# A change to a kernel

A Trainium2 kernel in raw Bass. Each change is traced through the code before it is run; then its result is given, and at the end why.

## The inputs

From the reference program:

~~~python
kernel_name = 'mk_decoder_postln_d1_seqx_r8_7aa371'
~~~

The reference program's inputs, by name, type and shape:

~~~text
x: float32 [2, 256, 256]
ctx_512: float32 [2, 512, 64]
L0_attn_Wq_down: float32 [64, 256]
L0_attn_bq_down: float32 [64]
L0_attn_Wkv_down: float32 [64, 256]
L0_attn_bkv_down: float32 [64]
L0_attn_Wq_up: float32 [128, 64]
L0_attn_bq_up: float32 [128]
L0_attn_Wk_up: float32 [128, 64]
L0_attn_bk_up: float32 [128]
L0_attn_Wv_up: float32 [256, 64]
L0_attn_bv_up: float32 [256]
L0_attn_Wo: float32 [256, 256]
L0_attn_bo: float32 [256]
L0_xattn_Wq: float32 [2048, 256]
L0_xattn_w_kc_q: float32 [16, 128, 192]
L0_xattn_w_kc_kv: float32 [16, 128, 64]
L0_xattn_W_qr: float32 [16, 192, 64]
L0_xattn_W_kr: float32 [16, 64, 64]
L0_xattn_Wo: float32 [256, 2048]
L0_ffn_gate: float32 [8, 256]
L0_ffn_expert_bias: float32 [8]
L0_ffn_w1: float32 [8, 128, 256]
L0_ffn_w2: float32 [8, 256, 128]
L0_ffn_w3: float32 [8, 128, 256]
L0_ffn_shared_w1: float32 [128, 256]
L0_ffn_shared_w2: float32 [256, 128]
L0_ffn_shared_w3: float32 [128, 256]
~~~

## The kernel

This version passes the check below. Parts that the changes do not touch are left out, as marked.

~~~python
from contextlib import ExitStack
import concourse.bass as bass
from concourse import mybir
F32 = mybir.dt.float32
F32R = mybir.dt.float32r
BF16 = mybir.dt.bfloat16
ACT = mybir.ActivationFunctionType
ALU = mybir.AluOpType
AX = mybir.AxisListType
P = 128
D = 256
T = 512
NT = T // P
SEQ = 256
NH = 16
HD = 16
NQUAD = NH // 4
NPAIR = NH // 2
LK = 512
DC = 64
NKC = LK // P
NE = 8
EPS = 1e-5
KROWS = 3 * HD
NUNIT = 2 * NPAIR
NGRP = 2 * NQUAD
ALAG = 2
LAG = 2
NQ = 2 * LAG + 1
def decoder_layer(nc, x, ctx, Wq_down, bq_down, Wkv_down, bkv_down, Wq_up, bq_up, Wk_up, bk_up, Wv_up,
# ... lines 31 to 33 left out
    with stack:
        def sb(name, shape, dt=F32, scope=stack):
            return scope.enter_context(nc.sbuf_tensor(name, shape, dt))
        def sem(name):
            return stack.enter_context(nc.semaphore(name))
        cx = ExitStack()
        rs = sb("rs", [P, T], scope=cx)
        wos_nat = sb("wos_nat", [P, 2, D], scope=cx)
        lat = sb("lat", [P, T], scope=cx)
        rtmp = sb("rtmp", [P, 2, T], scope=cx)
# ... lines 44 to 49 left out
        cx.close()
        probs = sb("probs", [P, 2, NKC, 512])
        ident = sb("ident", [P, P])
        identb = sb("identb", [P, P], BF16)
# ... lines 54 to 59 stand in the diff
        xT = x1T
        M_sb = sb("M_sb", [P, 2, NPAIR, P])
# ... lines 62 to 68 stand in the diff
        rstd = sb("rstd", [P, 3, NT, 2])
        early = ExitStack()
        ca = ExitStack()
        dense = sb("dense", [P, 2, 2, T], scope=ca)
        dhi = sb("dhi", [P, 2, 2, T], F32R, scope=ca)
        dlo = sb("dlo", [P, 2, 2, T], F32R, scope=ca)
        rc = sb("rc", [P, T], scope=ca)
        ca.close()
# ... lines 77 to 86 stand in the diff
        wq = sb("wq", [P, NH, D], scope=early)
        wcq = sb("wcq", [P, NH, 192], scope=early)
        wqr0 = sb("wqr0", [P, NH, DC], scope=early)
# ... lines 90 to 95 stand in the diff
        wkr = sb("wkr", [P, NPAIR, P], scope=early)
        bo_row = sb("bo_row", [P, D], scope=early)
        bv_row = sb("bv_row", [P, D], scope=early)
        bias_d = sb("bias_d", [P, 1], scope=early)
        bias_u = sb("bias_u", [P, 4], scope=early)
        mneg = sb("mneg", [P, 2, 2, 4], scope=early)
        mhi = sb("mhi", [P, 2, 2, 4], F32R, scope=early)
        msplit = sb("msplit", [P, 2, 2, 4, 2], scope=early)
        mT = sb("mT", [8, 2, SEQ], F32R, scope=early)
        kv_raw = sb("kv_raw", [P, 2 * NKC, DC], scope=early)
        kvc_sb = sb("kvc_sb", [P, NKC, DC], scope=early)
        kvs_sb = sb("kvs_sb", [P, NKC, DC], scope=early)
        kv_tmp = sb("kv_tmp", [P, 2 * NKC, DC], scope=early)
        early.close()
        late = ExitStack()
        ctxn = sb("ctxn", [P, NPAIR, T], scope=late)
        x2 = sb("x2", [P, NT, D], scope=late)
        x2T = sb("x2T", [P, 2, T], scope=late)
        y = sb("y", [P, NT, D], scope=late)
        xe = sb("xe", [P, 2, NE, 2, SEQ], BF16, scope=late)
        xs = sb("xs", [P, 4, 2, D], BF16, scope=late)
        sil = sb("sil", [P, 2, SEQ], scope=late)
        hid = sb("hid", [P, 2, SEQ], BF16, scope=late)
# ... lines 119 to 125 stand in the diff
        psums = sb("psums", [P, 2, 512], scope=late)
        xrcp = sb("xrcp", [P, 2, SEQ], scope=late)
        w1n = sb("w1n", [P, NE, D], BF16, scope=late)
        w3n = sb("w3n", [P, NE, D], BF16, scope=late)
        w2n = sb("w2n", [P, 2, NE, P], BF16, scope=late)
        w13T = sb("w13T", [P, NE, 2, 2, P], BF16, scope=late)
        sw13n = sb("sw13n", [P, 2, D], scope=late)
        sw2n = sb("sw2n", [P, 2, P], scope=late)
        sw13T = sb("sw13T", [P, 2, 2, P], scope=late)
        sw2T = sb("sw2T", [P, D], scope=late)
        gate_n = sb("gate_n", [NE, D], scope=late)
        gateT = sb("gateT", [P, 2, NE], scope=late)
        ebias = sb("ebias", [P, NE], scope=late)
        before = sb("before", [P, NE, NE], scope=late)
        gexp = sb("gexp", [P, NT, NE], scope=late)
        gsc = sb("gsc", [P, 4, NT, NE], scope=late)
        cmp = sb("cmp", [P, 2, NT, NE, NE], scope=late)
        late.close()
        ps = stack.enter_context(nc.psum_tensor("ps", [P, 8, 512], F32))
# ... lines 145 to 148 left out
        ld_bias = sem("ld_bias")
        ld_rope = sem("ld_rope")
        ld_rows = sem("ld_rows")
        ld_kv = sem("ld_kv")
        ld_wkr = sem("ld_wkr")
# ... lines 154 to 160 stand in the diff
        wd_ps = sem("wd_ps")
        wd_sb = sem("wd_sb")
# ... lines 163 to 172 left out
        half_sb = sem("half_sb")
        rot_tmp = sem("rot_tmp")
# ... lines 175 to 177 left out
        v_init = sem("v_init")
        hi_sb = sem("hi_sb")
        lo_sb = sem("lo_sb")
        scratch_w = [sem(f"scratch_w{h}") for h in range(2)]
        stack_ld = [sem(f"stack_ld{h}") for h in range(2)]
# ... lines 183 to 186 left out
        mT_ps = sem("mT_ps")
        mT_sb = sem("mT_sb")
        m_ld = [sem(f"m_ld{i}") for i in range(NGRP)]
# ... lines 190 to 203 left out
        WoT_out = sem("WoT_out")
        U_ps = sem("U_ps")
        U_out = sem("U_out")
        kv_rot = sem("kv_rot")
        kvT_ps = sem("kvT_ps")
        kvT_sb = sem("kvT_sb")
# ... lines 210 to 228 left out
        xm_sb = sem("xm_sb")
# ... lines 230 to 250 left out
        up_done = sem("up_done")
        sil_sb = sem("sil_sb")
# ... lines 253 to 259 stand in the diff
        @block.sync
        def _(sp):
            sp.dma_start(x_nat[:], x_rows).then_inc(ld_x, 16)
            sp.dma_start(wd_nat[0:DC, :], Wkv_down).then_inc(ld_down, 16)
            sp.dma_start(wd_nat[DC:P, :], Wq_down).then_inc(ld_down, 16)
# ... lines 265 to 273 stand in the diff
            sp.dma_start(wkr[DC:P, :, DC:P], kr[1]).then_inc(ld_wkr, 16)
            sp.dma_start(wqr0[:], W_qr[:, 0:P, :].rearrange("h q r -> q h r")).then_inc(ld_wqr, 16)
            qr = W_qr[:, P:192, :].rearrange("(p two) q r -> two q p r", two=2)
            sp.dma_start(wqr1[0:DC, :, :], qr[0]).then_inc(ld_wqr, 16)
            sp.dma_start(wqr1[DC:P, :, :], qr[1]).then_inc(ld_wqr, 16)
            def weights(g):
                hs = slice(4 * g, 4 * g + 4)
                sp.dma_start(wq[:, hs, :], xWq.rearrange("(h k) i -> k h i", k=P)[:, hs, :]).then_inc(ld_wg[g], 16)
                sp.dma_start(wcq[:, hs, :], w_kc_q.rearrange("h k q -> k h q")[:, hs, :]).then_inc(ld_wg[g], 16)
# ... lines 283 to 305 stand in the diff
            for i in range(NGRP):
                b, g = i // NQUAD, i % NQUAD
                sp.wait_ge(mT_sb, i + 1)
                for hh in range(4):
                    h = 4 * g + hh
                    r0 = 64 * (h % 2) + KROWS
                    sp.dma_start(QS[r0:r0 + 2, h // 2, b * SEQ:(b + 1) * SEQ].bitcast(F32),
                                 mT[2 * hh:2 * hh + 2, i % 2, :].bitcast(F32)).then_inc(m_ld[i], 16)
            sp.wait_ge(M_out, NPAIR)
            sp.wait_ge(U_out, NPAIR)
            sp.wait_ge(exp_sb, 4 * NGRP)
# ... lines 317 to 320 left out
            sp.dma_start(ebias[:], expert_bias.rearrange("(a e) -> a e", a=1).broadcast_to([P, NE])).then_inc(ld_sh, 16)
# ... lines 322 to 326 left out
        @block.gpsimd
        def _(pool):
            g = nc.gpsimd
            pool.dma_start(kv_raw[:], ctx.rearrange("b (j p) c -> p (b j) c", p=P)).then_inc(ld_kv, 16)
            pool.dma_start(kvc_sb[:], kv_c).then_inc(ld_kv, 16)
            pool.dma_start(kvs_sb[:], kv_s).then_inc(ld_kv, 16)
            g.memset(ident[:], 0.0).then_inc(consts, 1)
            pool.wait_ge(consts, 1)
# ... lines 335 to 345 stand in the diff
            g.memset(V1[:, :, :, HD:HD + 1], 1.0).then_inc(v_init, 1)
            pool.wait_ge(ld_wos, 16)
            for c in range(2):
                g.tensor_copy(WoP_nat[:, c, :, 0:HD],
                              wos_nat[:, c, :].rearrange("p (h r) -> p h r", r=HD)).then_inc(wop_pad, 1)
            g.memset(sel[:], 0.0).then_inc(consts, 1)
            pool.wait_ge(consts, 6)
            g.affine_select(out=sel[:].rearrange("p (g r) -> p g r", g=4), in_=sel[:].rearrange("p (g r) -> p g r", g=4),
                            pattern=[[-32, 4], [0, 32]], compare_op=ALU.not_equal, fill=1.0,
                            base=-HD, channel_multiplier=1).then_inc(consts, 1)
            g.tensor_copy(identb[:], ident[:]).then_inc(consts, 1)
            pool.wait_ge(ld_kv, 48)
            for b in range(2):
                bs = slice(NKC * b, NKC * b + NKC)
                H = DC // 2
                g.tensor_tensor(kv_tmp[:, bs, 0:H], kv_raw[:, bs, H:DC], kvs_sb[:, :, 0:H], ALU.mult).then_inc(kv_rot, 1)
                g.tensor_tensor(kv_tmp[:, bs, H:DC], kv_raw[:, bs, 0:H], kvs_sb[:, :, H:DC], ALU.mult).then_inc(kv_rot, 1)
                g.tensor_tensor(kv_dup[:, bs, 0, :], kv_raw[:, bs, :], kvc_sb[:], ALU.mult).then_inc(kv_rot, 1)
                pool.wait_ge(kv_rot, 5 * b + 3)
                g.tensor_tensor(kv_dup[:, bs, 0, :], kv_dup[:, bs, 0, :], kv_tmp[:, bs, :], ALU.add).then_inc(kv_rot, 1)
                pool.wait_ge(kv_rot, 5 * b + 4)
                g.tensor_copy(kv_dup[:, bs, 1, :], kv_dup[:, bs, 0, :]).then_inc(kv_rot, 1)
            pool.wait_ge(ld_rows, 32)
            pool.wait_ge(xT_ps, 2)
            for t in range(NT):
                g.tensor_tensor(x_nat[:, t, :], x_nat[:, t, :], bo_row[:], ALU.add).then_inc(xbo, 1)
# ... lines 372 to 379 left out
            pool.wait_ge(exp_sb, 4 * NGRP)
            pool.wait_ge(M_out, NPAIR)
            pool.wait_ge(U_out, NPAIR)
# ... lines 383 to 388 left out
            g.affine_select(out=before[:], in_=before[:], pattern=[[1, NE], [-1, NE]], compare_op=ALU.is_gt, fill=0.0,
                            base=0, channel_multiplier=0).then_inc(const2, 1)
            for n in range(NUNIT + LAG - 1):
                m = n - LAG
                if m >= 0:
                    s = m % 2
                    pool.wait_ge(xexp_sb, NKC * m + 2)
# ... lines 396 to 398 left out
                    for kc in range(2, NKC):
                        pool.wait_ge(xexp_sb, NKC * m + kc + 1)
# ... lines 401 to 406 left out
                if n == NPAIR + LAG + 2:
                    reciprocal_root(1, 0)
                if n == NPAIR + LAG + 3:
                    reciprocal_root(1, 1)
            reciprocal_root(1, 2)
            reciprocal_root(1, 3)
# ... lines 413 to 418 stand in the diff
                return ps[:, k, :]
            pe.wait_ge(consts, 2)
            pe.wait_ge(ld_x, 16)
            for c in range(2):
                for t in range(NT):
                    mm = pe.transpose(ps[:, c, t * P:(t + 1) * P], x_nat[:, t, c * P:(c + 1) * P], ident[:])
                mm.then_inc(xT_ps, 1)
            pe.wait_ge(ld_down, 32)
            for c in range(2):
                mm = pe.transpose(ps[:, 2, c * P:(c + 1) * P], wd_nat[:, c * P:(c + 1) * P], ident[:])
            mm.then_inc(wd_ps, 1)
            pe.wait_ge(ld_up, 48)
            pe.transpose(ps[:, 3, 0:P], wu_nat[:], ident[:])
            for c in range(2):
                mm = pe.transpose(ps[0:DC, 3, P + c * P:2 * P + c * P], wv_nat[:, c, :], ident[:])
# ... lines 434 to 441 left out
            for g in range(4):
                for c in range(2):
                    mm = pe.transpose(ps[:, 4 + g // 2, (g % 2) * D + c * P:(g % 2) * D + (c + 1) * P],
                                      WoP_nat[:, c, 4 * g:4 * g + 4, :].rearrange("p h r -> p (h r)"), ident[:])
# ... lines 446 to 448 left out
            for kq in range(2):
                rows = slice(DC * kq, DC * kq + DC)
                pe.matmul(bank(2 * kq), WuT[rows, :], lat[rows, :], start=True, stop=True).then_inc(up_ps, 1)
                for s in range(2):
                    mm = pe.matmul(ps[DC * s:DC * s + DC, 2 * kq + 1, :], WuT[rows, DC * (1 - s):DC * (1 - s) + DC],
# ... lines 454 to 459 left out
            mm.then_inc(v_ps, 1)
            pe.wait_ge(ld_wkr, 32)
# ... lines 462 to 474 stand in the diff
                n = 4 * i + j
                if n == 0:
# ... lines 477 to 483 stand in the diff
                    h = 4 * g + hp + 2 * k
                    r0 = 64 * (h % 2)
                    mm = pe.matmul(ps[:, n % 2, k * SEQ:(k + 1) * SEQ], QS[r0:r0 + KROWS, h // 2, t * P:(t + 1) * P],
                                   KS[r0:r0 + KROWS, h // 2, b * SEQ:(b + 1) * SEQ], start=True, stop=True)
# ... lines 488 to 494 stand in the diff
                mm.then_inc(mT_ps, 1)
            def attn_exp(i, j):
                b, g = i // NQUAD, i % NQUAD
                h = 4 * g + j
                n = 4 * i + j
                r0 = 64 * (h % 2)
                if j == 0:
                    pe.wait_ge(m_ld[i], 64)
                if n >= 2:
                    pe.wait_ge(exp_sb, n - 1)
                for kc in range(2):
                    mm = pe.matmul(ps[:, 2 + n % 2, kc * SEQ:(kc + 1) * SEQ],
                                   KS[r0:r0 + KROWS + 2, h // 2, b * SEQ + kc * P:b * SEQ + (kc + 1) * P],
                                   QS[r0:r0 + KROWS + 2, h // 2, b * SEQ:(b + 1) * SEQ], start=True, stop=True)
                mm.then_inc(exp_ps, 1)
            def attn_pv(i):
                b, g = i // NQUAD, i % NQUAD
# ... lines 512 to 526 left out
            def attn_proj(t, o, gs):
                pe.wait_ge(cn_sb, NQUAD * (t // 2 + 1))
# ... lines 529 to 532 left out
            def normed_T(k, src, t, bank_no):
                pe.wait_ge(norm_sb[k], t + 1)
                for c in range(2):
                    mm = pe.transpose(ps[:, bank_no, c * P:(c + 1) * P], src[:, t, c * P:(c + 1) * P], ident[:])
# ... lines 537 to 551 left out
                                   start=True, stop=True)
                mm.then_inc(C_ps, 1)
# ... lines 554 to 560 stand in the diff
                                          wo[:, c, (2 * p + k) * P:(2 * p + k + 1) * P], ident[:])
                mm.then_inc(WoT_ps, 1)
            def step_D(p):
# ... lines 564 to 566 left out
                for k in range(2):
                    o = ps[DC * k:DC * k + DC, 6, D:2 * D]
                    pe.matmul(o, wqr0[:, 2 * p + k, :], C_sb[:, k, :], start=True, stop=False)
                    mm = pe.matmul(o, wqr1[DC * k:DC * k + DC, p, :], C_sb[DC * k:DC * k + DC, 2, :], start=False, stop=True)
                mm.then_inc(D_ps, 1)
            def step_U(p):
                pe.wait_ge(WoT_out, p + 1)
                for k in range(2):
                    mm = pe.matmul(ps[DC * k:DC * k + DC, 5, 0:D], wckv[:, 2 * p + k, :], WoT_sb[:, k, :],
                                   start=True, stop=True)
                mm.then_inc(U_ps, 1)
            def step_M(p):
                pe.wait_ge(D_out, p + 1)
                pe.wait_ge(U_out, p + 1)
                for c in range(2):
                    mm = pe.matmul(ps[:, 5, D + c * P:D + (c + 1) * P], D_sb[:, c * P:(c + 1) * P], wkrT[:, p, :],
# ... lines 583 to 588 stand in the diff
                        attn_max(i, j)
                    if i >= ALAG:
                        attn_exp(i - ALAG, j)
                    if i >= ALAG + 1 and j == 0:
                        attn_pv(i - ALAG - 1)
                    if i >= ALAG + 1 and j == 2:
                        attn_sum(i - ALAG - 1)
                    if i == NGRP and j < 2:
                        if j == 0:
                            pe.wait_ge(max_sb, 4 * NGRP)
# ... lines 599 to 608 stand in the diff
                    pe.wait_ge(nT_sb[0], 2)
                    pe.wait_ge(D_out, NPAIR)
                    pe.wait_ge(M_out, NPAIR)
                if n == NPAIR:
                    pe.wait_ge(nT_sb[0], 4)
# ... lines 614 to 620 stand in the diff
            def xmax(n, r):
                b = n // NPAIR
                hh, qt = r // 2, r % 2
                u = 4 * n + r
                s = n % NQ
# ... lines 626 to 630 left out
                q = slice(qt * P, qt * P + P)
                o = bank(u % 2)
                pe.matmul(o, QA[:, s, hh, q], KA[:, b * LK:(b + 1) * LK], start=True, stop=False)
                pe.matmul(o, QB[0:DC, s, hh, q], KB[0:DC, b * LK:(b + 1) * LK],
                          start=False, stop=True).then_inc(xmax_ps, 1)
# ... lines 636 to 652 stand in the diff
                o = bank(2 + u % 2)
                pe.matmul(o, KA[:, k0:k0 + P], QA[:, s, :, :], start=True, stop=False)
                pe.matmul(o, KB[:, k0:k0 + P], QB[:, s, :, :], start=False, stop=True).then_inc(xexp_ps, 1)
            def xsum(n):
                if n == NUNIT - 1:
                    pe.wait_ge(xlast_sb, NKC - 1)
                else:
                    pe.wait_ge(xadd_sb, 3 * n + 3)
                for hh in range(2):
                    mm = pe.matmul(ps[DC * hh:DC * hh + DC, 4 + n % 2, SEQ:2 * SEQ], ones64[:],
                                   psums[:, n % 2, hh * SEQ:(hh + 1) * SEQ], start=True, stop=True)
                mm.then_inc(xsum_done, 1)
            def xpv(n, kc):
                b = n // NPAIR
                pe.wait_ge(xexp_sb, NKC * n + kc + 1)
                if kc == 0 and n >= 2:
                    pe.wait_ge(ctxn_sb, n - 1)
                for hh in range(2):
                    mm = pe.matmul(ps[DC * hh:DC * hh + DC, 4 + n % 2, 0:SEQ], kv_dup[:, NKC * b + kc, 0, :],
                                   probs[:, n % 2, kc, hh * SEQ:(hh + 1) * SEQ], start=(kc == 0), stop=(kc == NKC - 1))
# ... lines 673 to 707 left out
            def out_proj(t, p):
                o = ps[:, 7, 0:SEQ] if t < 2 else ps[:, t - 2, 0:SEQ]
                pe.wait_ge(ctxn_sb, NPAIR * (t // 2) + p + 1)
# ... lines 711 to 714 left out
                if t >= 2 and p == 0:
                    pe.wait_ge(xmax_sb, 4 * NUNIT)
                mm = pe.matmul(o, ctxn[:, p, t * P:(t + 1) * P], U_sb[:, p, :], start=(p == 0), stop=(p == NPAIR - 1))
                if p == NPAIR - 1:
# ... lines 719 to 725 left out
                                       start=(c == 0), stop=(c == 1))
                mm.then_inc(gate_ps, 1)
# ... lines 728 to 734 stand in the diff
                    pe.wait_ge(xe_sb, q - 1)
                pe.wait_ge(xs_sb, q + 1)
# ... lines 737 to 741 left out
            def up(q):
                b, e = q // (NE + 1), q % (NE + 1) - 1
                if q < 2:
                    pe.wait_ge(ctxn_sb, NUNIT - 1 + q)
# ... lines 746 to 757 left out
            def down(q):
                b, e = q // (NE + 1), q % (NE + 1) - 1
                pe.wait_ge(hid_sb, q + 1)
                if q == 0:
                    pe.wait_ge(xexp_sb, NKC * NUNIT)
# ... lines 763 to 773 left out
            for n in range(NUNIT + LAG + 1):
                for r in range(4):
# ... lines 776 to 785 left out
                    if n in (1, 2) and r >= 2:
                        if n == 1 and r == 2:
                            pe.wait_ge(mT_sb, NGRP)
                            pe.wait_ge(WoT_out, NPAIR)
# ... lines 790 to 860 left out
                    down(NE + 1 + e)
            down(2 * NE + 1)
# ... lines 863 to 878 stand in the diff
            a.activation(WuT[:], ps[:, 3, 0:P], ACT.Copy).then_inc(wu_sb, 1)
            a.activation(WvT[:], ps[0:DC, 3, P:3 * P], ACT.Copy).then_inc(wu_sb, 1)
            act.wait_ge(lat_ps, 1)
            act.wait_ge(ld_bias, 8 * 16)
            a.activation(lat[:], ps[:, 6, :], ACT.Identity, bias=bias_d[:, 0:1]).then_inc(lat_sb, 1)
            for kq in range(2):
                act.wait_ge(up_ps, 2 * kq + 1)
                a.activation(dense[:, kq, 0, :], ps[:, 2 * kq, :], ACT.Identity,
                             bias=bias_u[:, 2 * kq:2 * kq + 1]).then_inc(half_sb, 1)
                act.wait_ge(half_sb, kq + 1)
                a.activation(dhi[:, kq, 0, :], dense[:, kq, 0, :], ACT.Copy).then_inc(hi_sb, 1)
            for kq in range(2):
# ... lines 891 to 904 stand in the diff
                if j == 0 and i >= 2:
                    act.wait_ge(pv_done, i - 1)
                a.activation(probs[:, i % 2, j, :], ps[:, 2 + n % 2, :], ACT.Exp, scale=0.25).then_inc(exp_sb, 1)
            def step_C(p):
# ... lines 909 to 911 left out
                a.activation(C_sb[:].rearrange("p a b -> p (a b)"),
                             ps[:, 5:7, :].rearrange("p a b -> p (a b)")[:, 0:3 * D], ACT.Copy).then_inc(C_out, 1)
            def step_WoT(p):
# ... lines 915 to 917 left out
                a.activation(WoT_sb[:].rearrange("p a b -> p (a b)"), ps[:, 7, :], ACT.Copy).then_inc(WoT_out, 1)
            def step_D(p):
# ... lines 920 to 922 left out
                a.activation(D_sb[:], ps[:, 6, D:2 * D], ACT.Copy).then_inc(D_out, 1)
            def step_U(p):
                act.wait_ge(U_ps, p + 1)
                a.activation(U_sb[:, p, :], ps[:, 5, 0:D], ACT.Copy).then_inc(U_out, 1)
            def step_M(p):
                act.wait_ge(M_ps, p + 1)
                a.activation(M_sb[:, :, p, :], ps[:, 5, D:2 * D].rearrange("p (c m) -> p c m", c=2), ACT.Copy).then_inc(M_out, 1)
            steps = [step_C, step_WoT, step_D, step_U, step_M]
            def attn_ct(i):
                b, g = i // NQUAD, i % NQUAD
                act.wait_ge(pv_done, i + 1)
                a.activation(CT[:, g, b * SEQ:(b + 1) * SEQ], ps[:, 4, 0:SEQ], ACT.Copy).then_inc(ct_sb, 1)
            def normed_T(k, dst, t, bank_no):
# ... lines 936 to 941 stand in the diff
                        attn_exp(i - ALAG, j)
                    if i >= ALAG + 1 and j == 0:
# ... lines 944 to 956 stand in the diff
                    for hh in range(2):
                        h = slice(DC * hh, DC * hh + DC)
                        o = h if rows == 0 else slice(DC * (1 - hh), DC * (1 - hh) + DC)
                        a.activation(QA[o, n % NQ, hh, :], ps[h, 6, 0:SEQ], ACT.Copy).then_inc(qhi_sb, 1)
            def xexp(n, kc):
                u = NKC * n + kc
# ... lines 963 to 967 left out
            def expert_weights(m):
# ... lines 969 to 971 left out
                if m % 2 == 0:
                    a.activation(w13T[:, e, :, :, :].rearrange("p a b c -> p (a b c)"), o[:, 0:4 * P], ACT.Copy).then_inc(ew_sb, 1)
                else:
                    a.activation(w2T[:, e, :], o[:, 0:2 * P], ACT.Copy).then_inc(ew_sb, 1)
            def shared_weights(r):
                act.wait_ge(shw_ps, r + 1)
                if r < 2:
                    a.activation(sw13T[:, r].rearrange("p b c -> p (b c)"), ps[:, 7, 0:SEQ], ACT.Copy).then_inc(shw_sb, 1)
                elif r == 2:
                    a.activation(sw2T[:], ps[:, 7, 0:SEQ], ACT.Copy).then_inc(shw_sb, 1)
                else:
                    a.activation(gateT[:].rearrange("p a b -> p (a b)"), ps[:, 7, 0:2 * NE], ACT.Copy).then_inc(shw_sb, 1)
            def gate_exp(b, o):
                act.wait_ge(gate_ps, b + 1)
                a.activation(gexp[:, 2 * b:2 * b + 2].rearrange("p a b -> p (a b)"), o[:, 0:2 * NE], ACT.Exp,
                             scale=-1.0).then_inc(gexp_sb, 1)
            def scaled_T(q):
                act.wait_ge(xeT_ps, q + 1)
                a.activation(xe[:, q // NE, q % NE].rearrange("p c q -> p (c q)"),
                             ps[:, 6 + q % 2, 0:SEQ].bitcast(BF16), ACT.Copy).then_inc(xe_sb, 1)
            def silu(q):
                act.wait_ge(up_done, q + 1)
# ... lines 994 to 999 stand in the diff
                for r in range(4):
                    if LAG <= n < NUNIT + LAG:
                        xexp(n - LAG, r)
                    if r == 1 and n + 2 < NUNIT:
                        query_hi(n + 2)
                    if n == 0 and r == 0:
                        attn_ct(NGRP - 1)
# ... lines 1007 to 1017 left out
                        gate_exp(0, ps[:, 7, 0:SEQ])
                    if n >= NUNIT + 1:
# ... lines 1020 to 1026 stand in the diff
            normed_T(1, x2T, 3, 1)
            silu(4)
            gate_exp(1, ps[:, 0, :])
# ... lines 1030 to 1034 left out
                silu(NE + 2 + e)
                if e + 2 < NE:
                    scaled_T(NE + e + 2)
# ... lines 1038 to 1043 stand in the diff
            v.tensor_copy(WdT[:].rearrange("p a b -> p (a b)"), ps[:, 2, 0:D]).then_inc(wd_sb, 1)
            dve.wait_ge(wop_ps, 1)
            v.tensor_copy(WoPT[:].rearrange("p a b -> p (a b)"), ps[:, 4:6, :].rearrange("p a b -> p (a b)")).then_inc(wop_sb, 1)
            dve.wait_ge(ld_bias, 8 * 16)
            dve.wait_ge(ld_rope, 32)
            for kq in range(2):
                dve.wait_ge(hi_sb, kq + 1)
                v.tensor_tensor(dlo[:, kq, 0, :], dense[:, kq, 0, :], dhi[:, kq, 0, :].bitcast(F32), ALU.subtract).then_inc(lo_sb, 1)
                dve.wait_ge(up_ps, 2 * kq + 2)
                if kq == 1:
                    dve.wait_ge(rot_sb, 1)
                v.scalar_tensor_tensor(out=rtmp[:, 0, :], in0=ps[:, 2 * kq + 1, :], scalar=bias_u[:, 2 * kq + 1:2 * kq + 2],
                                       in1=rs[:], op0=ALU.add, op1=ALU.mult).then_inc(rot_tmp, 1)
                v.tensor_tensor(rtmp[:, 1, :], dense[:, kq, 0, :], rc[:], ALU.mult).then_inc(rot_tmp, 1)
                dve.wait_ge(rot_tmp, 2 * kq + 2)
                v.tensor_tensor(dense[:, kq, 1, :], rtmp[:, 0, :], rtmp[:, 1, :], ALU.add).then_inc(rot_sb, 1)
            dve.wait_ge(v_ps, 1)
            dve.wait_ge(ld_rows, 32)
# ... lines 1062 to 1068 left out
            for kq in range(2):
                dve.wait_ge(hi_sb, 2 + kq + 1)
                v.tensor_tensor(dlo[:, kq, 1, :], dense[:, kq, 1, :], dhi[:, kq, 1, :].bitcast(F32), ALU.subtract).then_inc(lo_sb, 1)
            dve.wait_ge(kvT_sb, 1)
            v.tensor_tensor(KA[DC:P, :], ps[DC:P, 0:2, :].rearrange("p a b -> p (a b)"), KA[DC:P, :].bitcast(F32),
                            ALU.subtract).then_inc(kvT_lo, 1)
            def attn_norm(i):
                b, g = i // NQUAD, i % NQUAD
                dve.wait_ge(sum_ps, i + 1)
                if i >= 1:
                    dve.wait_ge(cn_sb, i)
                v.reciprocal(rcp[:], ps[:, 4, SEQ:2 * SEQ]).then_inc(rcp_sb, 1)
                dve.wait_ge(rcp_sb, i + 1)
                c = slice(b * SEQ, (b + 1) * SEQ)
                v.tensor_tensor(CN[:, g, c], CT[:, g, c], rcp[:], ALU.mult).then_inc(cn_sb, 1)
            def norm_stats(k, t, src, base):
# ... lines 1085 to 1088 left out
                v.tensor_tensor(resid[:, t, :], src, base[:, t, :], ALU.add).then_inc(r_sb[k], 1)
# ... lines 1090 to 1093 left out
            def norm_apply(k, t, dst):
                dve.wait_ge(rstd_sb[k], t + 1)
                v.tensor_scalar(dst[:, t, :], resid[:, t, :], mv[:, k, t, 0:1], rstd[:, k, t, 1:2], ALU.subtract,
                                ALU.mult).then_inc(norm_sb[k], 1)
            for i in range(NGRP + ALAG):
                if i == NGRP + 1:
                    for t in range(2):
                        norm_apply(0, t, x1)
                for j in range(4):
                    if i < NGRP:
# ... lines 1104 to 1106 left out
                        if j == 0 and i >= 2:
                            dve.wait_ge(msplit_sb, i - 1)
# ... lines 1109 to 1116 stand in the diff
                        dve.wait_ge(mT_ps, i - 1)
                    v.tensor_copy(mhi[:, i % 2], mneg[:, i % 2]).then_inc(mhi_sb, 1)
                    dve.wait_ge(mhi_sb, i + 1)
# ... lines 1120 to 1125 stand in the diff
                        norm_stats(0, t, ps[:, t, 0:D], x_nat)
            def query_lo(n):
                for hh in range(2):
                    dve.wait_ge(qhi_sb, 4 * n + 4)
                    h = slice(DC * hh, DC * hh + DC)
                    v.tensor_tensor(QB[0:DC, n % NQ, hh, :], ps[h, 6, 0:SEQ], QA[h, n % NQ, hh, :].bitcast(F32),
                                    ALU.subtract).then_inc(qlo_sb, 1)
            def xmax(n, r):
                u = 4 * n + r
                hh, qt = r // 2, r % 2
                dve.wait_ge(xmax_ps, u + 1)
                v.tensor_reduce(xmneg[:, n % 4, qt, hh:hh + 1], ps[:, u % 2, :], AX.X, ALU.max,
# ... lines 1138 to 1158 left out
            def routing(b):
# ... lines 1160 to 1168 left out
                v.tensor_tensor(gsc[:, 2, ts], gsc[:, 1, ts], ebias[:].unsqueeze(1).broadcast_to([P, 2, NE]), ALU.add).then_inc(route[b], 1)
# ... lines 1170 to 1177 left out
                v.tensor_tensor(cmp[:, 1, ts], cmp[:, 1, ts], before[:].unsqueeze(1).broadcast_to([P, 2, NE, NE]), ALU.mult).then_inc(route[b], 1)
# ... lines 1179 to 1197 left out
            for n in range(NUNIT + LAG + 2):
# ... lines 1199 to 1233 left out
                if n == NUNIT + 1:
                    for kc in range(1, NKC):
                        dve.wait_ge(xexp_sb, NKC * (NUNIT - 1) + kc + 1)
                        if kc == 1:
                            dve.wait_ge(xsum_done, NUNIT - 2)
# ... lines 1239 to 1245 left out
            def hidden(q):
                dve.wait_ge(sil_sb, q + 1)
                b, e = q // (NE + 1), q % (NE + 1) - 1
                dst = hsh[:, b, :] if e < 0 else hid[:, q % 2, :]
                if q >= 2:
                    dve.wait_ge(down_done, q - 1)
                v.tensor_tensor(dst, sil[:, q % 2, :], ps[:, 4 + q % 2, SEQ:2 * SEQ], ALU.mult).then_inc(hid_sb, 1)
# ... lines 1253 to 1283 left out
def rotary_tables():
    import numpy as np
    half = np.arange(0, DC, 2, dtype=np.float32) / np.float32(DC)
# ... lines 1287 to 1311 left out
~~~

## The check

Each version is built for the chip and then run in the instruction-level simulator with its race detector on. The run must end, and the outputs must be finite and agree with the reference within bounds. A version can fail by a data race, a semaphore race, a deadlock, NaN or inf, wrong values, a read of memory that it has not written, or a refusal by the build. The simulator fills memory that was never written with NaN and refuses most reads of bytes that still belong to an earlier tile.

## Change 1, to the kernel above

~~~diff
--- before.py
+++ after.py
@@ -54,6 +54,7 @@
         ones64 = sb("ones64", [P, DC])
         eps_col = sb("eps_col", [P, 1])
         mhalf = sb("mhalf", [P, 1])
+        own_rows = sb("own_rows", [4, 2])
         x_nat = sb("x_nat", [P, NT, D])
         x1 = sb("x1", [P, NT, D])
         x1T = sb("x1T", [P, 2, T])
@@ -62,7 +63,7 @@
         U_sb = sb("U_sb", [P, NPAIR, D])
         kv_dup = sb("kv_dup", [P, 2 * NKC, 2, DC])
         KA = sb("KA", [P, 2 * LK], F32R)
-        KB = sb("KB", [DC + 2, 2 * LK], F32R)
+        KB = sb("KB", [DC + 4, 2 * LK], F32R)
         resid = sb("resid", [P, NT, D])
         stats = sb("stats", [P, NT, 6])
         mv = sb("mv", [P, 3, NT, 2])
@@ -77,10 +78,6 @@
         CT = sb("CT", [P, NQUAD, T], scope=early)
         CN = sb("CN", [P, NQUAD, T], scope=early)
         rcp = sb("rcp", [P, SEQ], scope=early)
-        C_sb = sb("C_sb", [P, 3, D], scope=early)
-        D_sb = sb("D_sb", [P, D], scope=early)
-        WoT_sb = sb("WoT_sb", [P, 2, D], scope=early)
-        wkrT = sb("wkrT", [P, NPAIR, P], scope=early)
         V1 = sb("V1", [P, NT, NH, 32], scope=early)
         WoPT = sb("WoPT", [P, 4, D], scope=early)
         sel = sb("sel", [P, P], scope=early)
@@ -90,6 +87,10 @@
         wqr1 = sb("wqr1", [P, NPAIR, DC], scope=early)
         wo = sb("wo", [P, 2, NH * P], scope=early)
         wckv = sb("wckv", [P, NH, DC], scope=early)
+        C_sb = sb("C_sb", [P, 3, D], scope=early)
+        D_sb = sb("D_sb", [P, D], scope=early)
+        WoT_sb = sb("WoT_sb", [P, 2, D], scope=early)
+        wkrT = sb("wkrT", [P, NPAIR, P], scope=early)
         WoP_nat = sb("WoP_nat", [P, 2, NH, 32], scope=early)
         QS = sb("QS", [P, NPAIR, T], F32R, scope=early)
         KS = sb("KS", [P, NPAIR, T], F32R, scope=early)
@@ -119,7 +120,7 @@
         hsh = sb("hsh", [P, 2, SEQ], scope=late)
         w2T = sb("w2T", [P, NE, D], BF16, scope=late)
         QA = sb("QA", [P, NQ, 2, SEQ], F32R, scope=late)
-        QB = sb("QB", [DC + 2, NQ, 2, SEQ], F32R, scope=late)
+        QB = sb("QB", [DC + 4, NQ, 2, SEQ], F32R, scope=late)
         xmneg = sb("xmneg", [P, 4, 2, 2], scope=late)
         xmhi = sb("xmhi", [P, 4, 2, 2], F32R, scope=late)
         xmsplit = sb("xmsplit", [P, 4, 2, 2, 2], scope=late)
@@ -154,7 +155,9 @@
         ld_wg = [sem(f"ld_wg{g}") for g in range(4)]
         ld_wqr = sem("ld_wqr")
         consts = sem("consts")
+        mask_set = sem("mask_set")
         zeros_ready = sem("zeros_ready")
+        ones_ready = sem("ones_ready")
         xT_ps = sem("xT_ps")
         xT_act = sem("xT_act")
         xT_dve = sem("xT_dve")
@@ -253,7 +256,7 @@
         hid_sb = sem("hid_sb")
         down_done = sem("down_done")
         stored = sem("stored")
-        scratch = nc.dram_tensor("head_scratch", [2, 2, 2, P, T], F32, kind="Internal").ap()
+        scratch = nc.dram_tensor("head_scratch", [2, 2, NPAIR, KROWS, T], F32, kind="Internal").ap()
         block = stack.enter_context(nc.Block())
         x_rows = x.rearrange("b (u p) d -> p (b u) d", p=P)
         wo_view = xWo.rearrange("(c p) n -> p c n", p=P)
@@ -265,9 +268,19 @@
             sp.dma_start(wu_nat[:, 0:DC], Wk_up).then_inc(ld_up, 16)
             sp.dma_start(wu_nat[:, DC:P], Wq_up).then_inc(ld_up, 16)
             sp.dma_start(wv_nat[:], Wv_up.rearrange("(c p) l -> p c l", p=P)).then_inc(ld_up, 16)
+            bd = bkv_down.rearrange("(p a) -> p a", a=1)
+            sp.dma_start(bias_d[0:DC, :], bd).then_inc(ld_bias, 16)
+            sp.dma_start(bias_d[DC:P, :], bq_down.rearrange("(p a) -> p a", a=1)).then_inc(ld_bias, 16)
+            for k, bias in enumerate([bk_up, bq_up]):
+                v = bias.rearrange("(p a) -> p a", a=1)
+                sp.dma_start(bias_u[:, 2 * k:2 * k + 1], v).then_inc(ld_bias, 16)
+                sp.dma_start(bias_u[0:DC, 2 * k + 1:2 * k + 2], v[DC:P]).then_inc(ld_bias, 16)
+                sp.dma_start(bias_u[DC:P, 2 * k + 1:2 * k + 2], v[0:DC]).then_inc(ld_bias, 16)
             sp.dma_start(rc[:], rope_c).then_inc(ld_rope, 16)
             sp.dma_start(rs[:], rope_s).then_inc(ld_rope, 16)
             sp.dma_start(wos_nat[:], Wo.rearrange("(c p) n -> p c n", p=P)).then_inc(ld_wos, 16)
+            sp.dma_start(bo_row[:], bo.rearrange("(a n) -> a n", a=1).broadcast_to([P, D])).then_inc(ld_rows, 16)
+            sp.dma_start(bv_row[:], bv_up.rearrange("(a n) -> a n", a=1).broadcast_to([P, D])).then_inc(ld_rows, 16)
             sp.wait_ge(zeros_ready, 1)
             kr = W_kr.rearrange("(p two) d r -> two d p r", two=2)
             sp.dma_start(wkr[0:DC, :, 0:DC], kr[0]).then_inc(ld_wkr, 16)
@@ -283,23 +296,26 @@
                 sp.dma_start(wckv[:, hs, :], w_kc_kv.rearrange("h k d -> k h d")[:, hs, :]).then_inc(ld_wg[g], 16)
                 sp.dma_start(wo[:, :, 512 * g:512 * g + 512], wo_view[:, :, 512 * g:512 * g + 512]).then_inc(ld_wg[g], 16)
             weights(0)
-            for half in range(2):
+            def heads_out(q, half):
                 for kq in range(2):
-                    sp.wait_ge(hi_sb, 2 * half + kq + 1)
-                    sp.dma_start(scratch[half, kq, 0], dhi[:, kq, half, :].bitcast(F32)).then_inc(scratch_w[half], 16)
-                    sp.wait_ge(lo_sb, 2 * half + kq + 1)
-                    sp.dma_start(scratch[half, kq, 1], dlo[:, kq, half, :].bitcast(F32)).then_inc(scratch_w[half], 16)
-                sp.wait_ge(scratch_w[half], 64)
+                    block = [scratch[half, kq, :, HD * w:HD * w + HD, :] for w in range(3)]
+                    for w in ((0, 1), (0, 2))[kq]:
+                        q.wait_ge(hi_sb, 2 * half + kq + 1)
+                        q.dma_start(block[w], dhi[:, kq, half, :].bitcast(F32)).then_inc(scratch_w[half], 16)
+                    q.wait_ge(lo_sb, 2 * half + kq + 1)
+                    q.dma_start(block[2 - kq], dlo[:, kq, half, :].bitcast(F32)).then_inc(scratch_w[half], 16)
+            def heads_in(q, half):
+                q.wait_ge(scratch_w[half], 96)
                 if half == 0:
-                    sp.wait_ge(zeros_ready, 2)
+                    q.wait_ge(ones_ready, 1)
                 for par in range(2):
-                    for row, (kp, qp) in enumerate([(0, 0), (0, 1), (1, 0)]):
-                        r0 = 64 * par + HD * row
-                        dst = slice(4 * half, 4 * half + 4)
-                        kh = scratch[half, 0, kp].rearrange("(p two r) t -> two r p t", two=2, r=HD)
-                        qh = scratch[half, 1, qp].rearrange("(p two r) t -> two r p t", two=2, r=HD)
-                        sp.dma_start(KS[r0:r0 + HD, dst, :].bitcast(F32), kh[par]).then_inc(stack_ld[half], 16)
-                        sp.dma_start(QS[r0:r0 + HD, dst, :].bitcast(F32), qh[par]).then_inc(stack_ld[half], 16)
+                    for kq, dst in enumerate([KS, QS]):
+                        src = scratch[half, kq].rearrange("(p two) r t -> two r p t", two=2)[par]
+                        q.dma_start(dst[64 * par:64 * par + KROWS, 4 * half:4 * half + 4, :].bitcast(F32), src).then_inc(stack_ld[half], 16)
+            heads_out(sp, 0)
+            heads_out(sp, 1)
+            heads_in(sp, 0)
+            heads_in(sp, 1)
             weights(1)
             weights(2)
             weights(3)
@@ -335,11 +351,16 @@
             g.affine_select(out=ident[:], in_=ident[:], pattern=[[-1, P]], compare_op=ALU.not_equal, fill=1.0,
                             base=0, channel_multiplier=1).then_inc(consts, 1)
             g.memset(wkr[:], 0.0).then_inc(zeros_ready, 1)
-            g.memset(KS[:].bitcast(F32), 1.0).then_inc(zeros_ready, 1)
-            g.memset(KB[:].bitcast(F32), 1.0).then_inc(zeros_ready, 1)
             g.memset(ones64[:], 1.0).then_inc(consts, 1)
             g.memset(eps_col[:], EPS).then_inc(consts, 1)
             g.memset(mhalf[:], -0.5).then_inc(consts, 1)
+            g.memset(own_rows[:], 1.0).then_inc(mask_set, 1)
+            pool.wait_ge(mask_set, 1)
+            g.affine_select(out=own_rows[:], in_=own_rows[:], pattern=[[-2, 2]], compare_op=ALU.is_ge, fill=0.0,
+                            base=0, channel_multiplier=1).then_inc(mask_set, 1)
+            pool.wait_ge(mask_set, 2)
+            g.affine_select(out=own_rows[:], in_=own_rows[:], pattern=[[2, 2]], compare_op=ALU.is_ge, fill=0.0,
+                            base=1, channel_multiplier=-1).then_inc(mask_set, 1)
             g.memset(V1[:], 0.0).then_inc(v_init, 1)
             g.memset(WoP_nat[:], 0.0).then_inc(v_init, 1)
             pool.wait_ge(v_init, 2)
@@ -413,6 +434,7 @@
             for t in range(NT):
                 reciprocal_root(2, t)
         STEPS = 5
+        PRE = 8
         @block.tensor
         def _(pe):
             def bank(k):
@@ -462,13 +484,6 @@
             for p in range(NPAIR):
                 mm = pe.transpose(ps[:, 6 + p // 4, (p % 4) * P:(p % 4 + 1) * P], wkr[:, p, :], ident[:])
             mm.then_inc(wkr_ps, 1)
-            pe.wait_ge(kv_rot, 10)
-            pe.wait_ge(half_sb, 1)
-            pe.wait_ge(rot_tmp, 2)
-            for j in range(2 * NKC):
-                mm = pe.transpose(ps[:, j // NKC, (j % NKC) * P:(j % NKC + 1) * P],
-                                  kv_dup[:, j, :, :].rearrange("p s d -> p (s d)"), ident[:])
-            mm.then_inc(kvT_ps, 1)
             def attn_max(i, j):
                 b, g = i // NQUAD, i % NQUAD
                 t, hp = 2 * b + j // 2, j % 2
@@ -477,7 +492,7 @@
                     pe.wait_ge(kvT_sb, 2)
                     pe.wait_ge(kvT_lo, 1)
                 if j == 0 and i < NQUAD and g % 2 == 0:
-                    pe.wait_ge(stack_ld[g // 2], 12 * 16)
+                    pe.wait_ge(stack_ld[g // 2], 4 * 16)
                 if n >= 2:
                     pe.wait_ge(max_sb, n - 1)
                 for k in range(2):
@@ -488,7 +503,7 @@
                 mm.then_inc(max_ps, 1)
             def attn_maxT(i):
                 pe.wait_ge(msplit_sb, i + 1)
-                pe.wait_ge(WoT_out, sum(1 for k in range(4 * i + 4) if k % STEPS == 1))
+                pe.wait_ge(WoT_out, sum(1 for k in range(min(PRE + 4 * i + 6, STEPS * NPAIR)) if k % STEPS == 1))
                 for u in range(2):
                     mm = pe.transpose(ps[0:8, 7, u * P:(u + 1) * P],
                                       msplit[:, i % 2, u, :, :].rearrange("p h s -> p (h s)"), ident[:])
@@ -554,7 +569,8 @@
             def step_WoT(p):
                 if p >= 1:
                     pe.wait_ge(WoT_out, p)
-                pe.wait_ge(mT_sb, min(NGRP, (STEPS * p + 1) // 4))
+                if STEPS * p + 1 - PRE >= 6:
+                    pe.wait_ge(mT_sb, min(NGRP, (STEPS * p - 1 - PRE) // 4))
                 for k in range(2):
                     for c in range(2):
                         mm = pe.transpose(ps[:, 7, k * D + c * P:k * D + (c + 1) * P],
@@ -583,6 +599,15 @@
                                    start=True, stop=True)
                 mm.then_inc(M_ps, 1)
             steps = [step_C, step_WoT, step_D, step_U, step_M]
+            for k in range(PRE):
+                steps[k % STEPS](k // STEPS)
+            pe.wait_ge(kv_rot, 10)
+            pe.wait_ge(half_sb, 1)
+            pe.wait_ge(rot_tmp, 2)
+            for j in range(2 * NKC):
+                mm = pe.transpose(ps[:, j // NKC, (j % NKC) * P:(j % NKC + 1) * P],
+                                  kv_dup[:, j, :, :].rearrange("p s d -> p (s d)"), ident[:])
+            mm.then_inc(kvT_ps, 1)
             for i in range(NGRP + ALAG):
                 for j in range(4):
                     if i < NGRP:
@@ -599,10 +624,11 @@
                         attn_proj(j, ps[:, j, 0:D], range(NQUAD))
                     if i == NGRP + 1 and 1 <= j < 3:
                         normed_T(0, x1, j - 1, j - 1)
-                    k = 4 * i + j
-                    steps[k % STEPS](k // STEPS)
-                if i < NGRP:
-                    attn_maxT(i)
+                    k = PRE + 4 * i + j
+                    if k < STEPS * NPAIR:
+                        steps[k % STEPS](k // STEPS)
+                    if 1 <= i <= NGRP and j == 1:
+                        attn_maxT(i - 1)
             def query(n):
                 b, p = n // NPAIR, n % NPAIR
                 if n == 0:
@@ -614,7 +640,7 @@
                 if n >= 1:
                     pe.wait_ge(qlo_sb, 2 * n)
                 if n >= 3:
-                    pe.wait_ge(xm_sb, n - 2)
+                    pe.wait_ge(xm_sb, 2 * (n - 2))
                 for c in range(2):
                     mm = pe.matmul(ps[:, 6, 0:SEQ], M_sb[:, c, p, :], x1T[:, c, b * SEQ:(b + 1) * SEQ], start=(c == 0), stop=(c == 1))
                 mm.then_inc(q_ps, 1)
@@ -636,17 +662,16 @@
             def xmaxT(n):
                 pe.wait_ge(xmsplit_sb, n + 1)
                 pe.wait_ge(qlo_sb, 2 * min(NUNIT, n + 3))
-                for hh in range(2):
-                    for qt in range(2):
-                        c0 = hh * SEQ + qt * P
-                        mm = pe.transpose(ps[0:2, 6, c0:c0 + P], xmsplit[:, n % 4, qt, hh, :], ident[:])
+                for qt in range(2):
+                    mm = pe.transpose(ps[0:4, 6, qt * P:(qt + 1) * P],
+                                      xmsplit[:, n % 4, qt, :, :].rearrange("p h s -> p (h s)"), ident[:])
                 mm.then_inc(xmT_ps, 1)
             def xexp(n, kc):
                 b = n // NPAIR
                 u = NKC * n + kc
                 s = n % NQ
                 if kc == 0:
-                    pe.wait_ge(xm_sb, n + 1)
+                    pe.wait_ge(xm_sb, 2 * n + 2)
                 if u >= 2:
                     pe.wait_ge(xexp_sb, u - 1)
                 k0 = b * LK + kc * P
@@ -728,7 +753,7 @@
             def scaled_T(b, e):
                 q = NE * b + e
                 if q == 0:
-                    pe.wait_ge(xm_sb, NUNIT)
+                    pe.wait_ge(xm_sb, 2 * NUNIT)
                 if q == 1:
                     pe.wait_ge(gexp_sb, 1)
                 if q >= 2:
@@ -863,16 +888,6 @@
         @block.scalar
         def _(act):
             a = nc.scalar
-            bd = bkv_down.rearrange("(p a) -> p a", a=1)
-            act.dma_start(bias_d[0:DC, :], bd).then_inc(ld_bias, 16)
-            act.dma_start(bias_d[DC:P, :], bq_down.rearrange("(p a) -> p a", a=1)).then_inc(ld_bias, 16)
-            for k, bias in enumerate([bk_up, bq_up]):
-                v = bias.rearrange("(p a) -> p a", a=1)
-                act.dma_start(bias_u[:, 2 * k:2 * k + 1], v).then_inc(ld_bias, 16)
-                act.dma_start(bias_u[0:DC, 2 * k + 1:2 * k + 2], v[DC:P]).then_inc(ld_bias, 16)
-                act.dma_start(bias_u[DC:P, 2 * k + 1:2 * k + 2], v[0:DC]).then_inc(ld_bias, 16)
-            act.dma_start(bo_row[:], bo.rearrange("(a n) -> a n", a=1).broadcast_to([P, D])).then_inc(ld_rows, 16)
-            act.dma_start(bv_row[:], bv_up.rearrange("(a n) -> a n", a=1).broadcast_to([P, D])).then_inc(ld_rows, 16)
             act.wait_ge(xT_ps, 1)
             a.activation(xT[:, 0, :], ps[:, 0, :], ACT.Copy).then_inc(xT_act, 1)
             act.wait_ge(wu_ps, 1)
@@ -891,14 +906,8 @@
                 act.wait_ge(rot_sb, kq + 1)
                 a.activation(dhi[:, kq, 1, :], dense[:, kq, 1, :], ACT.Copy).then_inc(hi_sb, 1)
             act.wait_ge(wkr_ps, 1)
-            act.wait_ge(scratch_w[1], 64)
             a.activation(wkrT[:].rearrange("p a b -> p (a b)"), ps[:, 6:8, :].rearrange("p a b -> p (a b)"),
                          ACT.Copy).then_inc(wkr_sb, 1)
-            act.wait_ge(kvT_ps, 1)
-            a.activation(KA[:], ps[:, 0:2, :].rearrange("p a b -> p (a b)"), ACT.Copy).then_inc(kvT_sb, 1)
-            act.wait_ge(zeros_ready, 3)
-            act.wait_ge(kvT_sb, 1)
-            a.activation(KB[0:DC, :], KA[0:DC, :].bitcast(F32), ACT.Copy).then_inc(kvT_sb, 1)
             def attn_exp(i, j):
                 n = 4 * i + j
                 act.wait_ge(exp_ps, n + 1)
@@ -936,6 +945,13 @@
                 act.wait_ge(nT_ps[k], t + 1)
                 a.activation(dst[:, :, t * P:(t + 1) * P], ps[:, bank_no, 0:D].rearrange("p (c q) -> p c q", c=2),
                              ACT.Copy).then_inc(nT_sb[k], 1)
+            for k in range(PRE):
+                steps[k % STEPS](k // STEPS)
+            act.wait_ge(kvT_ps, 1)
+            a.activation(KA[:], ps[:, 0:2, :].rearrange("p a b -> p (a b)"), ACT.Copy).then_inc(kvT_sb, 1)
+            act.wait_ge(ones_ready, 2)
+            act.wait_ge(kvT_sb, 1)
+            a.activation(KB[0:DC, :], KA[0:DC, :].bitcast(F32), ACT.Copy).then_inc(kvT_sb, 1)
             for i in range(NGRP + ALAG):
                 for j in range(4):
                     if i >= ALAG:
@@ -944,13 +960,14 @@
                         attn_ct(i - ALAG - 1)
                     if i == NGRP + 1 and 1 <= j < 3:
                         normed_T(0, x1T, j - 1, j - 1)
-                    k = 4 * i + j
-                    steps[k % STEPS](k // STEPS)
-                if i < NGRP:
-                    act.wait_ge(mT_ps, i + 1)
-                    if i >= 2:
-                        act.wait_ge(m_ld[i - 2], 64)
-                    a.activation(mT[:, i % 2, :], ps[0:8, 7, 0:SEQ], ACT.Copy).then_inc(mT_sb, 1)
+                    k = PRE + 4 * i + j
+                    if k < STEPS * NPAIR:
+                        steps[k % STEPS](k // STEPS)
+                    if 1 <= i <= NGRP and j == 1:
+                        act.wait_ge(mT_ps, i)
+                        if i >= 3:
+                            act.wait_ge(m_ld[i - 3], 64)
+                        a.activation(mT[:, (i - 1) % 2, :], ps[0:8, 7, 0:SEQ], ACT.Copy).then_inc(mT_sb, 1)
             def query_hi(n):
                 act.wait_ge(q_ps, n + 1)
                 for rows in range(2):
@@ -994,6 +1011,7 @@
                 if q >= 2:
                     act.wait_ge(hid_sb, q - 1)
                 a.activation(sil[:, q % 2, :], ps[:, 4 + q % 2, 0:SEQ], ACT.Silu).then_inc(sil_sb, 1)
+            act.wait_ge(mask_set, 3)
             query_hi(0)
             query_hi(1)
             for n in range(NUNIT + LAG + 1):
@@ -1020,7 +1038,9 @@
                         scaled_T(4 * (n - NUNIT - 1) + r)
                 if n < NUNIT:
                     act.wait_ge(xmT_ps, n + 1)
-                    a.activation(QB[DC:DC + 2, n % NQ, :, :].rearrange("p a b -> p (a b)"), ps[0:2, 6, :], ACT.Copy).then_inc(xm_sb, 1)
+                    for hh in range(2):
+                        a.activation(QB[DC:DC + 4, n % NQ, hh, :], ps[0:4, 6, 0:SEQ], ACT.Copy,
+                                     scale=own_rows[0:4, hh:hh + 1]).then_inc(xm_sb, 1)
             for q in range(4):
                 silu(q)
             normed_T(1, x2T, 2, 0)
@@ -1038,6 +1058,8 @@
         @block.vector
         def _(dve):
             v = nc.vector
+            v.memset(KS[:].bitcast(F32), 1.0).then_inc(ones_ready, 1)
+            v.memset(KB[:].bitcast(F32), 1.0).then_inc(ones_ready, 1)
             dve.wait_ge(xT_ps, 2)
             v.tensor_copy(xT[:, 1, :], ps[:, 1, :]).then_inc(xT_dve, 1)
             dve.wait_ge(wd_ps, 1)
@@ -1109,8 +1131,6 @@
                         v.tensor_reduce(mneg[:, i % 2, u, hp:4:2],
                                         ps[:, n % 2, :].rearrange("p (h k) -> p h k", h=2), AX.X, ALU.max,
                                         negate=True).then_inc(max_sb, 1)
-                    if i >= ALAG + 1 and j == 2:
-                        attn_norm(i - ALAG - 1)
                 if i < NGRP:
                     dve.wait_ge(max_sb, 4 * i + 4)
                     if i >= 2:
@@ -1120,6 +1140,8 @@
                     v.tensor_copy(msplit[:, i % 2, :, :, 0], mhi[:, i % 2].bitcast(F32))
                     v.tensor_tensor(msplit[:, i % 2, :, :, 1], mneg[:, i % 2], mhi[:, i % 2].bitcast(F32),
                                     ALU.subtract).then_inc(msplit_sb, 1)
+                if i >= ALAG + 1:
+                    attn_norm(i - ALAG - 1)
                 if i == NGRP:
                     dve.wait_ge(xbo, NT)
                     for t in range(2):
~~~

### Trace

**Step 1. Hunks in order.**
- `own_rows` [4, 2] added, 8 bytes per partition.
- `KB` and `QB` grow from 66 to 68 partitions; free bytes are unchanged.
- `C_sb`, `D_sb`, `WoT_sb`, `wkrT` move in scope `early` from after `rcp` to after `wckv`.
- Semaphores `mask_set`, `ones_ready` added.
- `scratch` becomes [2, 2, 8, 48, 512].
- SP takes the bias and row loads from ACT.
- `heads_out`/`heads_in` replace the scratch loop: 6 writes per half (96), 4 loads per half (64).
- Pool loses the ones memsets of `KS`/`KB` and gains the mask; DVE gains the memsets.
- `PRE = 8` fold steps run before the kv transposes and the attention loop, on PE and ACT.
- `attn_max` waits 4·16; `attn_maxT` moves one trip later; the `WoT_out` and `mT_sb` counts change.
- `xm_sb` counts double; `xmaxT` writes 4 rows.
- ACT drops `act.wait_ge(scratch_w[1], 64)` before `wkrT`.
- DVE moves `attn_norm` to the end of the trip.

**Step 2. Moved allocations.** `ca` holds `dense`, `dhi`, `dlo`, `rc` and is closed before any `early` tensor is entered, so both scopes begin at one base, just after `rstd`. Sizes in `ca`: `dense` 2·2·512·4 = 8192, so bytes 0–8192; `dhi` 8192–16384; `dlo` 16384–24576; `rc` 512·4 = 2048, so 24576–26624.

Old `early`: `CT` 4·512·4 = 8192, so 0–8192; `CN` to 16384; `rcp` 1024, to 17408; `C_sb` 3072, to 20480; `D_sb` 1024, to 21504; `WoT_sb` 2048, to 23552; `wkrT` 8·128·4 = 4096, to 27648; `V1` from 27648. So the old `V1` stands past the end of `ca` at 26624. The removed wait on `scratch_w[1]` before `wkrT` fits this overlay: `wkrT` lay on `dlo` and `rc`.

New `early`: `CT`, `CN`, `rcp` end at 17408. Then `V1` 4·16·32·4 = 8192, so 17408–25600. `WoPT` 4·256·4 = 4096, so 25600–29696. `sel` 512, to 30208, then `wq`. The hunk numbers leave no other tensor between these: old lines 77–86 are exactly the ten names shown.

So `V1` now covers `dlo` from 17408 to 24576 and the first 1024 bytes of `rc`, and `WoPT` covers the last 1024 bytes of `rc`. Is any of them written while `dlo` or `rc` is live?

**Step 3. `V1` against `rc`.** The writer of `rc` is SP: `sp.dma_start(rc[:], rope_c).then_inc(ld_rope, 16)`. Before it SP has only DMA starts and no wait. The writer of `V1` is Pool: `g.memset(V1[:], 0.0).then_inc(v_init, 1)`. Before it Pool waits on `consts` and `mask_set` only, both its own counts. Neither waits for the other: Pool's first wait on a load is `ld_wos`, which comes later, and the printed waits on `ld_rope` are DVE's. Both write bytes 24576–25600 of all 128 partitions. The architecture page of the Trainium skill says engines run in parallel and synchronize only through semaphores; none links these two accesses. This is a write-write race on every schedule.

**Step 4. `WoPT` against `rc`.** DVE runs `v.tensor_copy(WoPT[:]...)` after `dve.wait_ge(wop_ps, 1)`, and only then `dve.wait_ge(ld_rope, 32)`. The copy covers 25600–26624, the upper half of `rc`. PE's path to `wop_ps` has left-out lines, so an indirect order through the SP loads cannot be excluded or shown. Whatever the order, one loses: if `rc` lands first, its second half is gone before `v.tensor_tensor(rtmp[:, 1, :], dense[:, kq, 0, :], rc[:], ALU.mult)`; if it lands last, `WoPT` is spoiled.

**Step 5. `V1` against `dlo`.** `dlo[kq, half]` occupies 2048-byte blocks: (0,0) at 16384, (0,1) at 18432, (1,0) at 20480, (1,1) at 22528. Pool's memsets to zero and of the ones column reach the last three fully. DVE then writes `dlo[:, 1, 0, :]`, which destroys zeros and ones in `V1`. The fill of `V1` with values after `dve.wait_ge(v_ps, 1)` stands in left-out lines. Afterwards DVE writes `dlo[:, kq, 1, :]` over `V1` again. The values would therefore also be wrong, even without a race report.

**Step 6. Could the moved tensors be at fault themselves?** They now follow `wckv`. The sum of bytes ahead of them is at least 30208, above 26624, so `wkrT` no longer meets `dlo`; losing the `scratch_w[1]` wait is harmless there. The total of `early` is unchanged by a permutation, so no space question arises.

**Step 7. Scratch and stacks.** `heads_out` for kq 0 writes `dhi` to blocks 0 and 1 and `dlo` to block 2; for kq 1 `dhi` to 0 and 2, `dlo` to 1. That gives K (hi, hi, lo) and Q (hi, lo, hi), as the old row table had. Six writes give 96 per half, the value waited for. Source [128, 512] meets destination [8, 16, 512]: equal element counts, but whether the builder takes unequal ranks is not shown. `heads_in` loads 48 partitions from 0 and 64, four DMAs, 64 counts; `ones_ready` 1 covers the memset of `KS`.

**Step 8. Fold schedule.** At trip i the `maxT(i-1)` follows step index 8+4i+1, so 8+4(i−1)+6 steps are issued: the formula agrees. For `step_WoT`, with m = 5p+1−8, the number of `maxT` already issued is (m−2)//4 = (5p−1−8)//4, as written, from m = 6. At p = 7, m = 28, that is 6: trip 7, j = 0, with `maxT(0..5)` issued. No cycle here. With PRE = 8 the early steps use p = 0 and 1, covered by `weights(0)`, which SP issues before `heads_out`.

**Step 9. `attn_norm` later.** DVE trip i ends by waiting on `sum_ps` for i−3, which PE issues at trip i, j = 2. Before that PE needs `msplit_sb` i at `maxT(i-1)`, produced in DVE trip i−1. This ordering terminates.

**Step 10. Cross mask.** `own_rows[r, c]` keeps 1 where r−2c ≥ 0 and 1+2c−r ≥ 0: rows 0–1 for column 0, rows 2–3 for column 1. ACT waits `mask_set` 3; the output begins at partition 64 and the scale is a [4, 1] pointer. Two increments per unit make `2 * n + 2` right.

**Step 11. Weighing.** The overlay of `V1` on `dlo` and `rc` is met first. Pool's memset and SP's load of `rc` write the same bytes in the opening instructions with nothing between them, certain on every schedule; wrong values would follow behind it. A build refusal over the rank of the scratch DMA is only possible. The forecast is a data race.

Verdict before the run: it fails with a data race (chance of passing: 5 in 100).

### Result

The version failed with a data race.

~~~text
RaceCondition: Single-core race (core 0)
WRITE(rc) without proper synchronization with prior op WRITE(V1) which is Pool instruction #18, but this WRITE is only synchronized with Pool instructions through #4. The current op is SDMA packets on HWDGE queue of SP (qSPDynamicHW) engines 0,1,2,3,4,5,6,7,8,9,10,11,12,13,14,15 (#14 on engine 0).
Prior Instruction I-204 :  PL Memset out=[dt.float32@V1_set:[[2048, 128], [1, 2048]]] mode=Const constant=0  update:S[v_init]++1
Current Instruction I-66 :  SP DMACopy out=[dt.float32@rc_set:[[512, 128], [1, 512]]] in=[dt.float32@in_rope_c_set:[[512, 128], [1, 512]]] queue=qSPDynamicHW mode=Copy oob_is_err=True cce_op=AluOpType.bypass single_packet=False ant_dge_precooked=True  update:S[ld_rope]+=16
~~~

## Trying a fix

Steps 3 to 5 found it: the message's `WRITE(V1)` is Pool's memset, the current `WRITE(rc)` SP's load. Bytes 17408 to 26624 need a tensor written only after `ca` is dead; `QS` serves if `heads_in` waits for both scratch halves, leaving the fold tensors clear.

~~~diff
--- before.py
+++ after.py
@@ -79,4 +79,5 @@
         CN = sb("CN", [P, NQUAD, T], scope=early)
         rcp = sb("rcp", [P, SEQ], scope=early)
+        QS = sb("QS", [P, NPAIR, T], F32R, scope=early)
         V1 = sb("V1", [P, NT, NH, 32], scope=early)
         WoPT = sb("WoPT", [P, 4, D], scope=early)
@@ -93,5 +94,4 @@
         wkrT = sb("wkrT", [P, NPAIR, P], scope=early)
         WoP_nat = sb("WoP_nat", [P, 2, NH, 32], scope=early)
-        QS = sb("QS", [P, NPAIR, T], F32R, scope=early)
         KS = sb("KS", [P, NPAIR, T], F32R, scope=early)
         wkr = sb("wkr", [P, NPAIR, P], scope=early)
@@ -306,5 +306,6 @@
                     q.dma_start(block[2 - kq], dlo[:, kq, half, :].bitcast(F32)).then_inc(scratch_w[half], 16)
             def heads_in(q, half):
-                q.wait_ge(scratch_w[half], 96)
+                q.wait_ge(scratch_w[0], 96)
+                q.wait_ge(scratch_w[1], 96)
                 if half == 0:
                     q.wait_ge(ones_ready, 1)
~~~

`QS` fills 17408 to 33792, so `V1`, `WoPT` and the fold tensors start past `ca`. SP loads `QS` only after `lo_sb` 4 and 96 counts of each scratch half, which end the uses of `rc` and `dlo`. `heads_out` comes first, so the waits cannot deadlock; the space total stays equal. The main risk is a hidden fault: the `PRE` fold steps now write PSUM banks 5 to 7 before the attention waits, and their guards partly stand in left-out lines. Chance of passing: 66 in 100.

The patched version passed the check.

The pass confirms that `QS` can lie on the old bytes of `dlo` and `rc` under these waits, and the forecast's PSUM doubt did not come true; the patched version was not run on a chip. The patch cures the fault. It gives up the overlap of the half 0 reload with the half 1 writes, for the `KS` loads too, whose bytes do not need it. No run tested the added wait alone.

## Why change 1 failed

The deciding rule, from the architecture page of the Trainium skill, is that engines run in parallel and synchronize only through semaphores. Before the change, `C_sb`, `D_sb`, `WoT_sb` and `wkrT` kept `V1` at 27648, past `ca`. A chip would be harmed (not run): with Pool's memsets last, half of each `rc` row holds zeros and ones when DVE multiplies by it; with the load last, 1024 bytes of each `V1` row hold rope values, at least until DVE's later fill of `V1`, whose left-out lines do not show how many of them it rewrites.

The trace in hindsight. The forecast was right. Steps 2 and 3 decided it and hold: the pair of writes is that of the message, which prints no addresses; the byte sums follow from the printed shapes.

Steps 4 and 5 named further overlaps, `WoPT` on 25600–26624 and `V1` on `dlo`. The patched version has neither, with `V1` at 33792 and `WoPT` after it. Step 5's order of the `V1` fill and step 4's path to `wop_ps` rested on left-out lines, and no run shows those consequences.

The doubt in step 7 over unequal ranks in the scratch DMA is settled for the build, and the run of the patched version ended, so the fold schedule of step 8 met no deadlock: it keeps both.

To carry over. When tensors are reordered in a scope that overlays a closed one, recompute each later tensor's byte range against the closed scope's tensors. For each new overlap, find what orders the new tensor's first write after the old tensor's last use, early memsets above all.
